# A change to a kernel

A Trainium2 kernel in Tile. Each change is traced through the code before it is run; then its result is given, and at the end why.

## The inputs

The reference program's inputs, by name, type and shape:

~~~text
L0_attn_a_hidden_states: float32 [2, 512, 512]
L0_attn_a_q_codes: int32 [512, 4096]
L0_attn_a_q_scales: float32 [4, 4096]
L0_attn_a_k_codes: int32 [512, 1024]
L0_attn_a_k_scales: float32 [4, 1024]
L0_attn_a_v_codes: int32 [512, 1024]
L0_attn_a_v_scales: float32 [4, 1024]
L0_attn_a_o_codes: int32 [4096, 512]
L0_attn_a_o_scales: float32 [32, 512]
L0_attn_b_Wq: float32 [512, 512]
L0_attn_b_Wk: float32 [512, 128]
L0_attn_b_Wv: float32 [512, 128]
L0_attn_b_Wo: float32 [512, 512]
L0_ffn_gate_w: float32 [8, 512]
L0_ffn_lora_A: float32 [8, 64, 512]
L0_ffn_lora_B: float32 [8, 512, 64]
~~~

## The kernel

This version passes the check below.

~~~python
from contextlib import ExitStack
import numpy as np
import concourse.bass as bass
import concourse.tile as tile
from concourse import mybir
from concourse.bass import ts
from concourse.masks import make_causal_mask, make_identity
from concourse._compat import with_exitstack
F32 = mybir.dt.float32
I32 = mybir.dt.int32
F32R = mybir.dt.float32r
AF = mybir.ActivationFunctionType
ALU = mybir.AluOpType
AX = mybir.AxisListType
PSUM = bass.MemoryType.PSUM
P = 128
B, S, DM = 2, 512, 512
NT = S // P
NC = DM // P
A_NH, A_NKV, A_HD = 32, 8, 128
A_G = A_NH // A_NKV
U = 512
B_NH, B_NKV, B_HD = 32, 8, 16
B_G = B_NH // B_NKV
STRIP = 32
NCH = B_NH // 4
NE, RANK = 8, 64
EPS = 1e-5
MASK = -1e30
@with_exitstack
def kernel_body(
    ctx: ExitStack,
    tc: tile.TileContext,
    x_in: bass.AP,
    q_codes: bass.AP,
    q_scales: bass.AP,
    k_codes: bass.AP,
    k_scales: bass.AP,
    v_codes: bass.AP,
    v_scales: bass.AP,
    o_codes: bass.AP,
    o_scales: bass.AP,
    wq_b: bass.AP,
    wkv_b: bass.AP,
    wo_b: bass.AP,
    gate_w: bass.AP,
    lora_a: bass.AP,
    lora_b: bass.AP,
    rope_a: bass.AP,
    rope_b: bass.AP,
    out: bass.AP,
):
    nc = tc.nc
    const = ctx.enter_context(tc.tile_pool(name="const", bufs=1))
    big = ctx.enter_context(tc.tile_pool(name="big", bufs=2))
    small = ctx.enter_context(tc.tile_pool(name="small", bufs=4))
    x = {}
    def load_x(which):
        for b in range(B):
            xb = big.tile([P, NT, DM], F32, tag="big", name=f"x_{which}_{b}")
            for t in range(NT):
                nc.sync.dma_start(xb[:, t, :], x_in[b, ts(t, P), :])
                x[b, t] = xb[:, t, :]
    load_x("a")
    ident = const.tile([P, P], F32, tag="ident", name="ident")
    make_identity(nc, ident)
    mask = const.tile([P, P], F32, tag="mask", name="mask")
    make_causal_mask(nc, mask, MASK)
    eps = const.tile([P, 1], F32, tag="eps", name="eps")
    nc.gpsimd.memset(eps, EPS)
    order = const.tile([P, NE], F32, tag="order", name="order")
    for e in range(NE):
        nc.gpsimd.memset(order[:, e : e + 1], float(NE - e))
    def norm_transposed(b, which, pool, tag, take=None):
        var = small.tile([P, NT, 2], F32, tag="mv", name=f"mv_{which}_{b}")
        for t in range(NT):
            st = small.tile([P, 6], F32, tag="st", name=f"st_{which}_{b}_{t}")
            nc.vector.bn_stats(st, x[b, t])
            nc.vector.bn_aggr(var[:, t, :], st)
        std = small.tile([P, NT], F32, tag="std", name=f"std_{which}_{b}")
        nc.scalar.activation(std, var[:, :, 1], AF.Sqrt, bias=eps)
        rstd = small.tile([P, NT], F32, tag="rstd", name=f"rstd_{which}_{b}")
        nc.vector.reciprocal(rstd, std)
        xT = None if take else xtp.tile([P, NC, S], F32, tag="xnT", name=f"xnT_{which}_{b}")
        for t in range(NT):
            xn = x[b, t] if take else lnp.tile([P, DM], F32, tag="xn", name=f"xn_{which}_{b}_{t}")
            nc.vector.tensor_scalar(
                xn, x[b, t], var[:, t, 0:1], rstd[:, t : t + 1], ALU.subtract, ALU.mult
            )
            pt = pool.tile([P, NC, P], F32, tag=tag, name=f"pxT_{which}_{b}_{t}")
            for c in range(NC):
                nc.tensor.transpose(pt[:, c, :], xn[:, ts(c, P)], ident)
            if take:
                take(t, pt)
            else:
                nc.scalar.copy(xT[:, :, ts(t, P)], pt)
        return xT
    with ExitStack() as actx:
        wpool = actx.enter_context(tc.tile_pool(name="w", bufs=4))
        wkvp = actx.enter_context(tc.tile_pool(name="wkv", bufs=2))
        xp = actx.enter_context(tc.tile_pool(name="xa", bufs=1))
        kvp = actx.enter_context(tc.tile_pool(name="kv", bufs=4))
        tabs = actx.enter_context(tc.tile_pool(name="tabs", bufs=1))
        rp = actx.enter_context(tc.tile_pool(name="rope", bufs=2))
        qtp = actx.enter_context(tc.tile_pool(name="qT", bufs=4))
        pp = actx.enter_context(tc.tile_pool(name="p", bufs=2))
        ptp = actx.enter_context(tc.tile_pool(name="pT", bufs=2))
        atp = actx.enter_context(tc.tile_pool(name="attnT", bufs=2))
        ps_mm = actx.enter_context(tc.tile_pool(name="ps_mm", bufs=2, space=PSUM))
        ps_sc = actx.enter_context(tc.tile_pool(name="ps_sc", bufs=2, space=PSUM))
        ps_tp = actx.enter_context(tc.tile_pool(name="ps_tp", bufs=2, space=PSUM))
        ps_o = actx.enter_context(tc.tile_pool(name="ps_o", bufs=2, space=PSUM))
        def own_scales(scales, rows, what):
            sc = rp.tile([P, P], F32, tag="own", name=f"rows_{what}")
            nc.sync.dma_start(sc[:rows], scales.rearrange("u (r d) -> (u r) d", d=P))
            tp = ps_tp.tile([P, P], F32, tag="tp", name=f"ps_s_{what}")
            nc.tensor.transpose(tp[:, :rows], sc[:rows], ident[:rows, :rows])
            own = tabs.tile([P, P], F32, tag=f"s{what}", name=f"s_{what}")
            nc.vector.tensor_copy(own[:, :rows], tp[:, :rows])
            return own
        def whole(codes, u, what, pool=wpool):
            cd = big.tile([P, NC * U], I32, tag="big", name=f"codes_{what}_{u}")
            nc.sync.dma_start(cd, codes[u])
            w = pool.tile([P, NC, U], F32R, tag="w", name=f"w_{what}_{u}")
            nc.scalar.activation(w.rearrange("p c n -> p (c n)"), cd, AF.Copy, bias=-8.0)
            return w
        def halves(src, hi, lo):
            nc.scalar.copy(hi, src)
            nc.vector.tensor_tensor(lo, src, hi.bitcast(F32), ALU.subtract)
        own = {
            "k": own_scales(k_scales, 2 * 4 * NC, "k"),
            "v": own_scales(v_scales, 2 * 4 * NC, "v"),
            "q": own_scales(q_scales, 8 * 4 * NC, "q"),
        }
        so = own_scales(o_scales, A_NH * NC, "o")
        tab = tabs.tile([P, 2, S], F32, tag="tab", name="tab")
        nc.sync.dma_start(tab, rope_a)
        tri = tabs.tile([P, S], F32, tag="tri", name="tri")
        nc.gpsimd.memset(tri[:, : S - P], 0.0)
        nc.gpsimd.tensor_copy(tri[:, S - P :], mask)
        xh, xl = {}, {}
        for b in range(B):
            xh[b] = xp.tile([P, NC, S], F32R, tag=f"xh{b}", name=f"xh_{b}")
            xl[b] = xp.tile([P, NC, S], F32R, tag=f"xl{b}", name=f"xl_{b}")
            norm_transposed(
                b, "a", ps_tp, "tp",
                lambda t, pt, b=b: halves(pt, xh[b][:, :, ts(t, P)], xl[b][:, :, ts(t, P)]),
            )
        acc = {b: xp.tile([P, NC, S], F32, tag=f"acc{b}", name=f"acc_{b}") for b in range(B)}
        def projected(kind, w, u, h, b, nm):
            r = rp.tile([P, S], F32, tag=f"r{kind}", name=f"r_{nm}")
            for c in range(NC):
                ps = ps_mm.tile([P, S], F32, tag="mm", name=f"ps_{nm}_{c}")
                nc.tensor.matmul(ps, w[:, c, ts(h, A_HD)], xh[b][:, c, :], start=True, stop=False)
                nc.tensor.matmul(ps, w[:, c, ts(h, A_HD)], xl[b][:, c, :], start=False, stop=True)
                n = (u * NC + c) * 4 + h
                s = own[kind][:, n : n + 1]
                if c == 0:
                    nc.scalar.activation(r, ps, AF.Copy, scale=s)
                else:
                    nc.vector.scalar_tensor_tensor(r, ps, s, r, ALU.mult, ALU.add)
                yield
            return r
        def rotated(dst, kind, w, u, h, b, nm):
            r = yield from projected(kind, w, u, h, b, nm)
            rs = rp.tile([P, S], F32, tag=f"rs{kind}", name=f"rs_{nm}")
            nc.vector.tensor_tensor(rs[0:64], r[64:128], tab[64:128, 1, :], ALU.mult)
            nc.vector.tensor_tensor(rs[64:128], r[0:64], tab[0:64, 1, :], ALU.mult)
            nc.gpsimd.tensor_tensor(r, r, tab[:, 0, :], ALU.mult)
            nc.gpsimd.tensor_tensor(dst, r, rs, ALU.add)
            yield
        def values_of(dst, w, u, h, b, nm):
            r = yield from projected("v", w, u, h, b, nm)
            tp = ps_tp.tile([P, NT, P], F32, tag="tp", name=f"tp_{nm}")
            for t in range(NT):
                nc.tensor.transpose(tp[:, t, :], r[:, ts(t, P)], ident)
            nc.scalar.copy(dst, tp)
            yield
        def softmaxed(prs, qT, kT, nm):
            for i in range(NT):
                n = (i + 1) * P
                if i % 2 == 0:
                    den = small.tile([P, 2], F32, tag="den", name=f"den_{nm}_{i}")
                sc = ps_sc.tile([P, S], F32, tag="sc", name=f"sc_{nm}_{i}")
                nc.tensor.matmul(sc[:, :n], qT[:, ts(i, P)], kT[:, :n], start=True, stop=True)
                nmx = small.tile([P, 1], F32, tag="nmx", name=f"nmx_{nm}_{i}")
                nc.vector.tensor_tensor_reduce(
                    sc[:, :n], sc[:, :n], tri[:, S - n :], -(A_HD**-0.5), 3e38,
                    ALU.add, ALU.min, nmx,
                )
                pr = pp.tile([P, n], F32, tag=f"p{i}", name=f"p_{nm}_{i}")
                nc.scalar.activation(
                    pr, sc[:, :n], AF.Exp, bias=nmx, scale=-1.0,
                    accum_out=den[:, i % 2 : i % 2 + 1],
                )
                prs.append(pr)
                if i % 2:
                    rden = small.tile([P, 2], F32, tag="rden", name=f"rden_{nm}_{i}")
                    nc.vector.reciprocal(rden, den)
                    for j in (i - 1, i):
                        nc.gpsimd.tensor_scalar(
                            prs[j], prs[j], rden[:, j % 2 : j % 2 + 1], 1.0, ALU.mult, ALU.mult
                        )
                yield
        def weighted(ah, al, prs, v, nm):
            pT = ptp.tile([P, NT, S], F32, tag="pT", name=f"pT_{nm}")
            for i in range(NT):
                tp = ps_tp.tile([P, NT, P], F32, tag="tp", name=f"tp_{nm}_{i}")
                for j in range(i + 1):
                    nc.tensor.transpose(tp[:, j, :], prs[i][:, ts(j, P)], ident)
                nc.scalar.copy(pT[:, 0 : i + 1, ts(i, P)], tp[:, 0 : i + 1, :])
                yield
            av = ps_tp.tile([P, S], F32, tag="tp", name=f"av_{nm}")
            for j in range(NT):
                nc.tensor.matmul(
                    av[:, j * P :], v[:, j, :], pT[:, j, j * P :], start=(j == 0), stop=(j == NT - 1)
                )
            halves(av, ah, al)
            yield
        def output(w, h, head, b, ah, al, nm):
            for n in range(NC):
                ps = ps_o.tile([P, S], F32, tag="o", name=f"ps_o_{nm}_{n}")
                nc.tensor.matmul(ps, w[:, h, ts(n, P)], ah, start=True, stop=False)
                nc.tensor.matmul(ps, w[:, h, ts(n, P)], al, start=False, stop=True)
                s, to = so[:, head * NC + n : head * NC + n + 1], acc[b][:, n, :]
                if head == 0:
                    nc.scalar.activation(to, ps, AF.Copy, scale=s)
                elif n == 0:
                    part = rp.tile([P, S], F32, tag="part", name=f"part_{nm}")
                    nc.scalar.activation(part, ps, AF.Copy, scale=s)
                    nc.gpsimd.tensor_tensor(to, to, part, ALU.add)
                else:
                    nc.vector.scalar_tensor_tensor(to, ps, s, to, ALU.mult, ALU.add)
                yield
        def in_turn(*stages):
            stages = list(stages)
            while stages:
                stages = [st for st in stages if next(st, stages) is not stages]
        kTs, vs, wkv = {}, {}, {}
        def keys_values(g):
            u, h = divmod(g, 4)
            if h == 0:
                wkv["k"] = whole(k_codes, u, "k", wkvp)
                wkv["v"] = whole(v_codes, u, "v", wkvp)
            for b in range(B):
                kTs[g, b] = kvp.tile([P, S], F32, tag="kT", name=f"kT_{g}_{b}")
                vs[g, b] = kvp.tile([P, NT, P], F32, tag="v", name=f"v_{g}_{b}")
                yield from rotated(kTs[g, b], "k", wkv["k"], u, h, b, f"k_{g}_{b}")
                yield from values_of(vs[g, b], wkv["v"], u, h, b, f"v_{g}_{b}")
        def some(stage, n):
            for _ in range(n):
                next(stage, None)
                yield
        in_turn(keys_values(0))
        units = [(g, b, h) for g in range(A_NKV) for b in range(B) for h in range(A_G)]
        wq, wo, qTs, prs, ats = {}, {}, {}, {}, {}
        for n in range(len(units) + 4):
            turn = []
            def at(lag):
                if 0 <= n - lag < len(units):
                    g, b, h = units[n - lag]
                    return (g, b, h, f"{g}_{b}_{h}")
            if at(3):
                g, b, h, nm = at(3)
                ats[g, b, h] = [
                    atp.tile([P, S], F32R, tag=f"a{k}", name=f"a{k}_{nm}") for k in "hl"
                ]
                turn.append(weighted(*ats[g, b, h], prs.pop((g, b, h)), vs[g, b], nm))
            if at(0):
                g, b, h, nm = at(0)
                if (b, h) == (0, 0):
                    wq[g] = whole(q_codes, g, "q")
                    wo[g] = whole(o_codes, g, "o")
                    more = keys_values(g + 1) if g + 1 < A_NKV else iter(())
                qTs[g, b, h] = qtp.tile([P, S], F32, tag="qT", name=f"qT_{nm}")
                turn.append(rotated(qTs[g, b, h], "q", wq[g], g, h, b, f"q_{nm}"))
            if at(4):
                g, b, h, nm = at(4)
                turn.append(output(wo[g], h, g * A_G + h, b, *ats.pop((g, b, h)), nm))
            if at(2):
                g, b, h, nm = at(2)
                prs[g, b, h] = []
                turn.append(softmaxed(prs[g, b, h], qTs.pop((g, b, h)), kTs[g, b], nm))
            turn.append(some(more, 3))
            in_turn(*turn)
        load_x("r")
        for b in range(B):
            for t in range(NT):
                tp = ps_tp.tile([P, NC, P], F32, tag="tp", name=f"px_{b}_{t}")
                for n in range(NC):
                    nc.tensor.transpose(tp[:, n, :], acc[b][:, n, ts(t, P)], ident)
                nc.vector.tensor_tensor(
                    x[b, t], x[b, t], tp.rearrange("p n f -> p (n f)"), ALU.add
                )
    xtp = ctx.enter_context(tc.tile_pool(name="xnT", bufs=2))
    lnp = ctx.enter_context(tc.tile_pool(name="ln", bufs=2))
    w2 = ctx.enter_context(tc.tile_pool(name="w2", bufs=1))
    gw = w2.tile([P, NC, NE], F32, tag="gw", name="gw")
    nc.sync.dma_start(gw, gate_w)
    la = w2.tile([P, NC, NE * RANK], F32, tag="la", name="la")
    nc.sync.dma_start(la, lora_a.rearrange("(c p) n -> p c n", p=P))
    lb = w2.tile([P, NC, DM], F32, tag="lb", name="lb")
    nc.sync.dma_start(lb, lora_b.rearrange("(c p) n -> p c n", p=P))
    wq2 = w2.tile([P, NC, DM], F32, tag="wq2", name="wq2")
    nc.sync.dma_start(wq2, wq_b.rearrange("(c p) n -> p c n", p=P))
    wkv2 = w2.tile([P, NC, 256], F32, tag="wkv2", name="wkv2")
    nc.sync.dma_start(wkv2, wkv_b.rearrange("(c p) n -> p c n", p=P))
    wo2 = w2.tile([P, B_G, DM], F32, tag="wo2", name="wo2")
    for kh in range(2):
        for s in range(4):
            nc.sync.dma_start(
                wo2[s * STRIP + kh * B_HD : s * STRIP + (kh + 1) * B_HD, :, :],
                wo_b[ts(kh * 4 + s, B_G * B_HD), :].rearrange("(g d) n -> d g n", d=B_HD),
            )
    tabb = w2.tile([P, NT, 4, B_HD], F32, tag="tabb", name="tabb")
    nc.sync.dma_start(tabb, rope_b)
    tri = w2.tile([P, S], F32, tag="tri", name="tri")
    nc.gpsimd.memset(tri[:, : S - P], 0.0)
    nc.gpsimd.tensor_copy(tri[:, S - P :], mask)
    qpads = [w2.tile([P, B_NH, STRIP], F32, tag=f"qpad{n}", name=f"qpad_{n}") for n in range(NT)]
    kpads = [w2.tile([P, B_NKV, STRIP], F32, tag=f"kpad{n}", name=f"kpad_{n}") for n in range(2)]
    vpads = [
        w2.tile([P, NT, 2, 4, STRIP], F32, tag=f"vpad{n}", name=f"vpad_{n}") for n in range(B)
    ]
    for pad in (*qpads, *kpads, *vpads):
        nc.gpsimd.memset(pad, 0.0)
    for pad in kpads:
        nc.gpsimd.memset(pad[:, :, B_HD : B_HD + 1], -1.0)
    pick = w2.tile([P, NCH, 4, NCH], F32, tag="pick", name="pick")
    nc.gpsimd.memset(pick, 0.0)
    for ch in range(NCH):
        nc.gpsimd.memset(pick[:, ch, :, ch : ch + 1], 1.0)
    temps = ctx.enter_context(tc.tile_pool(name="temps", bufs=4))
    gate = ctx.enter_context(tc.tile_pool(name="gate", bufs=1))
    bp = ctx.enter_context(tc.tile_pool(name="b", bufs=1))
    qtp = ctx.enter_context(tc.tile_pool(name="qT2", bufs=4))
    ptp = ctx.enter_context(tc.tile_pool(name="pT2", bufs=30))
    ps2 = ctx.enter_context(tc.tile_pool(name="ps2", bufs=6, space=PSUM))
    ps_nd = ctx.enter_context(tc.tile_pool(name="ps_nd", bufs=1, space=PSUM))
    def experts(b, which, store):
        xT = norm_transposed(b, which, ps2, "ps")
        nm = f"{which}_{b}"
        def st(tag, n=1):
            return gate.tile([P, NT, n], F32, tag=tag, name=f"{tag}_{nm}")
        def each(a):
            return a.to_broadcast([P, NT, NE])
        lg = ps2.tile([P, NT, NE], F32, tag="ps", name=f"lg_{nm}")
        for t in range(NT):
            for c in range(NC):
                nc.tensor.matmul(
                    lg[:, t, :], xT[:, c, ts(t, P)], gw[:, c, :], start=(c == 0), stop=(c == NC - 1)
                )
        mx, pr, den, rden = st("gmx"), st("gp", NE), st("gden"), st("grden")
        nc.vector.tensor_reduce(mx, lg, AX.X, ALU.max)
        nc.vector.tensor_tensor(pr, lg, each(mx), ALU.subtract)
        nc.scalar.activation(pr, pr, AF.Exp)
        nc.vector.tensor_reduce(den, pr, AX.X, ALU.add)
        nc.vector.reciprocal(rden, den)
        nc.vector.tensor_tensor(pr, pr, each(rden), ALU.mult)
        best, hot = [], []
        left = pr
        for n in range(2):
            m, key, km, oh = st(f"m{n}"), st(f"key{n}", NE), st(f"km{n}"), st(f"oh{n}", NE)
            nc.vector.tensor_reduce(m, left, AX.X, ALU.max)
            nc.vector.tensor_tensor(key, left, each(m), ALU.is_equal)
            nc.vector.tensor_tensor(
                key, key, order.unsqueeze(1).to_broadcast([P, NT, NE]), ALU.mult
            )
            nc.vector.tensor_reduce(km, key, AX.X, ALU.max)
            nc.vector.tensor_tensor(oh, key, each(km), ALU.is_equal)
            best.append(m)
            hot.append(oh)
            if n == 0:
                left = st("left", NE)
                nc.vector.scalar_tensor_tensor(left, oh, -2.0, pr, ALU.mult, ALU.add)
        tot, rtot, w = st("tot"), st("rtot"), st("gw", NE)
        nc.vector.tensor_tensor(tot, best[0], best[1], ALU.add)
        nc.vector.reciprocal(rtot, tot)
        nc.vector.tensor_tensor(w, hot[0], hot[1], ALU.add)
        nc.vector.tensor_tensor(w, w, pr, ALU.mult)
        nc.vector.tensor_tensor(w, w, each(rtot), ALU.mult)
        we = []
        for t in range(NT):
            wt = temps.tile([P, NE, RANK], F32, tag="t", name=f"we_{nm}_{t}")
            nc.gpsimd.tensor_copy(wt, w[:, t, :].unsqueeze(2).to_broadcast([P, NE, RANK]))
            we.append(wt.rearrange("p e r -> p (e r)"))
        hT = xtp.tile([P, NC, S], F32, tag="xnT", name=f"hT_{nm}")
        for er in range(NC):
            ph = ps2.tile([P, S], F32, tag="ps", name=f"ph_{nm}_{er}")
            for c in range(NC):
                nc.tensor.matmul(
                    ph, la[:, c, ts(er, P)], xT[:, c, :], start=(c == 0), stop=(c == NC - 1)
                )
            nc.scalar.copy(hT[:, er, :], ph)
        for er in range(NC):
            tp = ps2.tile([P, NT, P], F32, tag="ps", name=f"wT_{nm}_{er}")
            for t in range(NT):
                nc.tensor.transpose(tp[:, t, :], we[t][:, ts(er, P)], ident)
            nc.vector.tensor_tensor(
                hT[:, er, :], hT[:, er, :], tp.rearrange("p t n -> p (t n)"), ALU.mult
            )
        for t in range(NT):
            py = ps2.tile([P, DM], F32, tag="ps", name=f"py_{nm}_{t}")
            for c in range(NC):
                nc.tensor.matmul(
                    py, hT[:, c, ts(t, P)], lb[:, c, :], start=(c == 0), stop=(c == NC - 1)
                )
            nc.vector.tensor_tensor(x[b, t], x[b, t], py, ALU.add)
            if store:
                nc.sync.dma_start(out[b, ts(t, P), :], x[b, t])
    def rope_heads(pad, ps, nh, t, first, nm):
        hd = B_HD // 2
        src = ps.rearrange("p (h d) -> p h d", d=B_HD)
        rc = temps.tile([P, B_NH, B_HD], F32, tag="t", name=f"rc_{nm}")
        rs = temps.tile([P, B_NH, B_HD], F32, tag="t", name=f"rs_{nm}")
        cos, sin = tabb[:, t, first : first + 1, :], tabb[:, t, first + 1 : first + 2, :]
        nc.vector.tensor_tensor(rc[:, :nh], src, cos.to_broadcast([P, nh, B_HD]), ALU.mult)
        for to, of in ((0, hd), (hd, 0)):
            nc.vector.tensor_tensor(
                rs[:, :nh, to : to + hd],
                src[:, :, of : of + hd],
                sin[:, :, to : to + hd].to_broadcast([P, nh, hd]),
                ALU.mult,
            )
        nc.gpsimd.tensor_tensor(pad[:, :, :B_HD], rc[:, :nh], rs[:, :nh], ALU.add)
    def attention_b(b):
        xT = norm_transposed(b, "b", ps2, "ps")
        kT = bp.tile([P, 2, S], F32, tag="kT", name=f"kT_b_{b}")
        v = vpads[b]
        for t in range(NT):
            nm = f"b_{b}_{t}"
            qpad, kpad = qpads[t], kpads[t % 2]
            pq = ps2.tile([P, DM], F32, tag="ps", name=f"pq_{nm}")
            for c in range(NC):
                nc.tensor.matmul(
                    pq, xT[:, c, ts(t, P)], wq2[:, c, :], start=(c == 0), stop=(c == NC - 1)
                )
            rope_heads(qpad, pq, B_NH, t, 2, f"q{nm}")
            pkv = ps2.tile([P, DM], F32, tag="ps", name=f"pkv_{nm}")
            for c in range(NC):
                nc.tensor.matmul(
                    pkv[:, :256], xT[:, c, ts(t, P)], wkv2[:, c, :], start=(c == 0), stop=(c == NC - 1)
                )
            rope_heads(kpad, pkv[:, 0:128], B_NKV, t, 0, f"k{nm}")
            for kh in range(2):
                nc.scalar.copy(
                    v[:, t, kh, :, kh * B_HD : (kh + 1) * B_HD],
                    pkv[:, 128 + kh * 64 : 192 + kh * 64].rearrange("p (s d) -> p s d", d=B_HD),
                )
            tp = ps2.tile([P, 2, P], F32, tag="ps", name=f"tpk_{nm}")
            kf = kpad.rearrange("p h d -> p (h d)")
            for c in range(2):
                nc.tensor.transpose(tp[:, c, :], kf[:, ts(c, P)], ident)
            nc.scalar.copy(kT[:, :, ts(t, P)], tp)
        def transposed(g, which):
            qT = qtp.tile([P, 2, S], F32, tag="qT", name=f"qT_b_{b}_{g}_{which}")
            for kh in range(2):
                tp = ps2.tile([P, NT, P], F32, tag="ps", name=f"tpq_b_{b}_{g}_{kh}_{which}")
                ch = kh * B_G + g
                for t in range(NT):
                    qf = qpads[t].rearrange("p h d -> p (h d)")
                    nc.tensor.transpose(tp[:, t, :], qf[:, ts(ch, P)], ident)
                nc.scalar.copy(qT[:, kh, :], tp.rearrange("p t q -> p (t q)"))
            return qT
        def maxima(g, qT):
            for i, khs in ((3, (0,)), (3, (1,)), (2, (0,)), (2, (1,)), (1, (0, 1)), (0, (0, 1))):
                n = (i + 1) * P
                for s in range(4):
                    sc = ps2.tile([P, S], F32, tag="ps", name=f"sc_b_{b}_{g}_{i}_{khs[0]}_{s}")
                    for m, kh in enumerate(khs):
                        nc.tensor.matmul(
                            sc[:, m * n : (m + 1) * n],
                            qT[s * STRIP : s * STRIP + B_HD, kh, ts(i, P)],
                            kT[s * STRIP : s * STRIP + B_HD, kh, :n],
                            start=True,
                            stop=True,
                        )
                    for m, kh in enumerate(khs):
                        one = sc[:, m * n : (m + 1) * n]
                        head = (kh * B_G + g) * 4 + s
                        nc.vector.tensor_tensor_reduce(
                            one, one, tri[:, S - n :], 1.0, -3e38, ALU.add, ALU.max,
                            qpads[i][:, head, B_HD : B_HD + 1],
                        )
                    yield
        def probabilities(g, qT, pTs):
            for j, khs in ((0, (0,)), (0, (1,)), (1, (0,)), (1, (1,)), (2, (0, 1)), (3, (0, 1))):
                n = S - j * P
                for s in (2, 3, 0, 1):
                    st = ps2.tile([P, S], F32, tag="ps", name=f"st_b_{b}_{g}_{j}_{khs[0]}_{s}")
                    pT = ptp.tile([P, S], F32, tag="pT", name=f"pT_b_{b}_{g}_{j}_{khs[0]}_{s}")
                    for m, kh in enumerate(khs):
                        nc.tensor.matmul(
                            st[:, m * n : (m + 1) * n],
                            kT[s * STRIP : s * STRIP + B_HD + 1, kh, ts(j, P)],
                            qT[s * STRIP : s * STRIP + B_HD + 1, kh, j * P :],
                            start=True,
                            stop=True,
                        )
                    w = n * len(khs)
                    nc.scalar.activation(pT[:, :w], st[:, :w], AF.Exp)
                    diag = pT[:, :w].rearrange("p (m n) -> p m n", n=n)[:, :, :P]
                    nc.gpsimd.affine_select(
                        diag, diag, [[0, len(khs)], [1, P]], ALU.is_ge, 0.0,
                        base=0, channel_multiplier=-1,
                    )
                    for m, kh in enumerate(khs):
                        pTs[j, kh, s] = pT[:, m * n : (m + 1) * n]
                    yield
        def values(g, pTs, den, num):
            for j in range(NT):
                for kh in range(2):
                    ch = kh * B_G + g
                    first, last = j == kh == 0, j == NT - 1 and kh == 1
                    for s in range(4):
                        nc.tensor.matmul(
                            num[ts(s, STRIP), j * P :], v[:, j, kh, s, :], pTs[j, kh, s],
                            start=first, stop=last,
                        )
                    for s in range(4):
                        nc.tensor.matmul(
                            den[ts(s, STRIP), j * P :],
                            pick[:, ch].rearrange("p r c -> p (r c)"),
                            pTs[j, kh, s],
                            start=first and g == 0,
                            stop=last and g == B_G - 1,
                        )
                    yield
        den = ps_nd.tile([P, S], F32, tag="den", name=f"den_b_{b}")
        oNs = []
        qT = transposed(0, "m")
        for _ in maxima(0, qT):
            pass
        due = iter(())
        for g in range(B_G):
            qT = transposed(g, "p")
            pTs = {}
            steps = [probabilities(g, qT, pTs)]
            if g + 1 < B_G:
                steps.insert(0, maxima(g + 1, transposed(g + 1, "m")))
            n = 0
            while steps:
                for step in list(steps):
                    if next(step, steps) is steps:
                        steps.remove(step)
                n += 1
                if n % 3 == 0:
                    next(due, None)
            for _ in due:
                pass
            num = ps_nd.tile([P, S], F32, tag="num", name=f"num_b_{b}_{g}")
            oN = bp.tile([P, S], F32, tag=f"oN{g}", name=f"oN_b_{b}_{g}")
            def rest(g=g, pTs=pTs, num=num, oN=oN):
                yield from values(g, pTs, den, num)
                nc.scalar.copy(oN, num)
            oNs.append(oN)
            due = rest()
        for _ in due:
            pass
        rden = bp.tile([P, S], F32, tag="rden", name=f"rden_b_{b}")
        nc.vector.reciprocal(rden, den)
        for g in range(B_G):
            rb = temps.tile([P, S], F32, tag="t", name=f"rb_b_{b}_{g}")
            nc.vector.stream_shuffle(rb, rden, [kh * B_G + g for kh in range(2) for _ in range(B_HD)])
            nc.vector.tensor_tensor(oNs[g], oNs[g], rb, ALU.mult)
        for i in range(NT):
            po = ps2.tile([P, DM], F32, tag="ps", name=f"po_{b}_{i}")
            for g in range(B_G):
                nc.tensor.matmul(
                    po, oNs[g][:, ts(i, P)], wo2[:, g, :], start=(g == 0), stop=(g == B_G - 1)
                )
            nc.vector.tensor_tensor(x[b, i], x[b, i], po, ALU.add)
    experts(0, "f1", False)
    attention_b(0)
    experts(1, "f1", False)
    attention_b(1)
    experts(0, "f2", True)
    experts(1, "f2", True)
def _rope_a():
    f4 = np.float32
    inv = (f4(1.0) / f4(10000.0) ** (np.arange(0, A_HD, 2, dtype=f4) / f4(A_HD))).astype(f4)
    f = np.arange(S, dtype=f4)[:, None] * inv[None, :]
    cos, sin = np.cos(f.astype(np.float64)).T, np.sin(f.astype(np.float64)).T
    c, s = np.concatenate([cos, cos]), np.concatenate([sin, -sin])
    return np.ascontiguousarray(np.stack([c, s], axis=1).astype(f4))
def _rope_b():
    f4 = np.float32
    theta, factor, hi, lo, length = f4(500000.0), f4(32.0), f4(4.0), f4(1.0), f4(1024.0)
    idx = np.arange(0, B_HD, 2, dtype=f4) / f4(B_HD)
    freq = (f4(1.0 / (2.0 * np.pi)) * theta ** (-idx)).astype(f4)
    low, high = f4(1.0 / 1024.0), f4(4.0 / 1024.0)
    scaled = np.where(freq < low, freq / factor, freq)
    smooth = np.clip((length * freq - lo) / (hi - lo), f4(0.0), f4(1.0))
    mid = (f4(1.0) - smooth) * (freq / factor) + smooth * freq
    freq = np.where((freq >= low) & (freq <= high), mid, scaled).astype(f4)
    phase = (f4(2.0 * np.pi) * np.arange(S, dtype=f4))[:, None] * freq[None, :]
    cos, sin = np.cos(phase.astype(np.float64)), np.sin(phase.astype(np.float64))
    c, s = np.concatenate([cos, cos], axis=1), np.concatenate([-sin, sin], axis=1)
    scale = B_HD**-0.5
    tab = np.stack([c, s, c * scale, s * scale], axis=1).astype(f4)
    return np.ascontiguousarray(tab.reshape(NT, P, 4, B_HD).transpose(1, 0, 2, 3))
def _codes_in(codes, split):
    a = codes.reshape(NC, P, -1, U)
    if split:
        a = a.reshape(NC, P, -1, 4, A_HD // 2, 2).swapaxes(4, 5)
    return a.reshape(NC, P, -1, U).transpose(2, 1, 0, 3).reshape(-1, P, NC * U)
def _scales_in(scales, split):
    a = scales
    if split:
        a = a.reshape(NC, -1, 4, A_HD // 2, 2).swapaxes(3, 4)
    return a.reshape(NC, -1, U).transpose(1, 0, 2).reshape(-1, NC * U)
def kernel(**inputs):
    import concourse.bacc as _bacc
    from concourse.bass_utils import run_bass_kernel_spmd as _run
    a = {name: np.asarray(v) for name, v in inputs.items()}
    pa, pb, pf = "L0_attn_a_", "L0_attn_b_", "L0_ffn_"
    laid = {"x": a[pa + "hidden_states"]}
    for w in "qkv":
        laid[w + "_codes"] = _codes_in(a[f"{pa}{w}_codes"], w != "v")
        laid[w + "_scales"] = _scales_in(a[f"{pa}{w}_scales"], w != "v")
    laid["o_codes"] = (
        a[pa + "o_codes"].reshape(A_NKV, A_G, P, DM).transpose(0, 2, 1, 3).reshape(A_NKV, P, A_G * DM)
    )
    laid["o_scales"] = a[pa + "o_scales"].reshape(A_NKV, A_G * DM)
    laid["wq_b"] = (
        a[pb + "Wq"].reshape(DM, 2, 4, B_G, B_HD).transpose(0, 1, 3, 2, 4).reshape(DM, DM)
    )
    laid["wkv_b"] = np.concatenate([a[pb + "Wk"], a[pb + "Wv"]], axis=1)
    laid["wo_b"] = a[pb + "Wo"]
    laid["gate_w"] = a[pf + "gate_w"].reshape(NE, NC, P).transpose(2, 1, 0)
    laid["lora_a"] = a[pf + "lora_A"].reshape(NE * RANK, DM).T
    laid["lora_b"] = a[pf + "lora_B"].transpose(0, 2, 1).reshape(NE * RANK, DM)
    laid["rope_a"] = _rope_a()
    laid["rope_b"] = _rope_b()
    nc = _bacc.Bacc("TRN2", target_bir_lowering=False, num_devices=1)
    arrays, args = {}, []
    for name, v in laid.items():
        v = np.ascontiguousarray(v)
        arrays[f"in_{name}_dram"] = v
        args.append(
            nc.dram_tensor(
                f"in_{name}_dram", v.shape, mybir.dt.from_np(v.dtype), kind="ExternalInput"
            ).ap()
        )
    args.append(nc.dram_tensor("out_0_dram", (B, S, DM), F32, kind="ExternalOutput").ap())
    with tile.TileContext(nc) as tc:
        kernel_body(tc, *args)
    r = _run(nc, [arrays], core_ids=[0])
    return r.results[0]["out_0_dram"]
~~~

## The check

Each version is built for the chip and then run in the instruction-level simulator with its race detector on. The run must end, and the outputs must be finite and agree with the reference within bounds. A version can fail by a data race, a semaphore race, a deadlock, NaN or inf, wrong values, a read of memory that it has not written, or a refusal by the build. The simulator fills memory that was never written with NaN and refuses most reads of bytes that still belong to an earlier tile. Tile gives a tile its slot at its first write; tiles of one tag take their slots in the order in which the code first writes them, while other ready work may be reordered; a deadlock over slots is found when the kernel is built. The race detector takes semaphore waits and drains, with what follows from them, as order. Queue order serves between TensorE's matmuls and transposes, except in the row-tile case below; on another engine it does not order a compute instruction's write after an earlier compute instruction's read, whatever the distance. It also counts as data races, when nothing orders them, two engines on one PSUM bank and 32-partition quadrant, reads included; two matmuls from different row tiles of one tiling mode into one bank and quadrant; and two Pool instructions in which different Q7 cores both read or both write the same 16 partitions, the cores being counted from each operand's start partition. A wait on an engine's compute instruction covers its earlier compute instructions. Most reads of SBUF or PSUM bytes last written under another tensor's name are refused, padding included.

## Change 1, to the kernel above

~~~diff
--- before.py
+++ after.py
@@ -293,7 +293,6 @@
                     x[b, t], x[b, t], tp.rearrange("p n f -> p (n f)"), ALU.add
                 )
     xtp = ctx.enter_context(tc.tile_pool(name="xnT", bufs=2))
-    lnp = ctx.enter_context(tc.tile_pool(name="ln", bufs=2))
     w2 = ctx.enter_context(tc.tile_pool(name="w2", bufs=1))
     gw = w2.tile([P, NC, NE], F32, tag="gw", name="gw")
     nc.sync.dma_start(gw, gate_w)
@@ -317,34 +316,63 @@
     tri = w2.tile([P, S], F32, tag="tri", name="tri")
     nc.gpsimd.memset(tri[:, : S - P], 0.0)
     nc.gpsimd.tensor_copy(tri[:, S - P :], mask)
-    qpads = [w2.tile([P, B_NH, STRIP], F32, tag=f"qpad{n}", name=f"qpad_{n}") for n in range(NT)]
+    qpads = {
+        (b, t): w2.tile([P, B_NH, STRIP], F32, tag=f"qpad{b}{t}", name=f"qpad_{b}_{t}")
+        for b in range(B)
+        for t in range(NT)
+    }
     kpads = [w2.tile([P, B_NKV, STRIP], F32, tag=f"kpad{n}", name=f"kpad_{n}") for n in range(2)]
     vpads = [
         w2.tile([P, NT, 2, 4, STRIP], F32, tag=f"vpad{n}", name=f"vpad_{n}") for n in range(B)
     ]
-    for pad in (*qpads, *kpads, *vpads):
+    for pad in (*qpads.values(), *kpads, *vpads):
         nc.gpsimd.memset(pad, 0.0)
     for pad in kpads:
         nc.gpsimd.memset(pad[:, :, B_HD : B_HD + 1], -1.0)
-    pick = w2.tile([P, NCH, 4, NCH], F32, tag="pick", name="pick")
+    pick = w2.tile([P, B * NCH, 2, B * NCH], F32, tag="pick", name="pick")
     nc.gpsimd.memset(pick, 0.0)
-    for ch in range(NCH):
-        nc.gpsimd.memset(pick[:, ch, :, ch : ch + 1], 1.0)
+    for n in range(B * NCH):
+        nc.gpsimd.memset(pick[:, n, :, n : n + 1], 1.0)
     temps = ctx.enter_context(tc.tile_pool(name="temps", bufs=4))
+    wep = ctx.enter_context(tc.tile_pool(name="we", bufs=2))
     gate = ctx.enter_context(tc.tile_pool(name="gate", bufs=1))
     bp = ctx.enter_context(tc.tile_pool(name="b", bufs=1))
     qtp = ctx.enter_context(tc.tile_pool(name="qT2", bufs=4))
-    ptp = ctx.enter_context(tc.tile_pool(name="pT2", bufs=30))
-    ps2 = ctx.enter_context(tc.tile_pool(name="ps2", bufs=6, space=PSUM))
+    ptp = ctx.enter_context(tc.tile_pool(name="pT2", bufs=12))
+    ps_sc = ctx.enter_context(tc.tile_pool(name="ps_sc2", bufs=4, space=PSUM))
     ps_nd = ctx.enter_context(tc.tile_pool(name="ps_nd", bufs=1, space=PSUM))
+    ps_x = ctx.enter_context(tc.tile_pool(name="ps_x", bufs=2, space=PSUM))
+    def norm_parts(b, which):
+        var = small.tile([P, NT, 2], F32, tag="mv", name=f"mv_{which}_{b}")
+        for t in range(NT):
+            st = small.tile([P, 6], F32, tag="st", name=f"st_{which}_{b}_{t}")
+            nc.vector.bn_stats(st, x[b, t])
+            nc.vector.bn_aggr(var[:, t, :], st)
+        std = small.tile([P, NT], F32, tag="std", name=f"std_{which}_{b}")
+        nc.scalar.activation(std, var[:, :, 1], AF.Sqrt, bias=eps)
+        rstd = small.tile([P, NT], F32, tag="rstd", name=f"rstd_{which}_{b}")
+        nc.vector.reciprocal(rstd, std)
+        yield
+        xT = xtp.tile([P, NC, S], F32, tag="xnT", name=f"xnT_{which}_{b}")
+        for t in range(NT):
+            xn = temps.tile([P, DM], F32, tag="t", name=f"xn_{which}_{b}_{t}")
+            nc.vector.tensor_scalar(
+                xn, x[b, t], var[:, t, 0:1], rstd[:, t : t + 1], ALU.subtract, ALU.mult
+            )
+            pt = ps_x.tile([P, NC, P], F32, tag="x", name=f"pxT_{which}_{b}_{t}")
+            for c in range(NC):
+                nc.tensor.transpose(pt[:, c, :], xn[:, ts(c, P)], ident)
+            nc.scalar.copy(xT[:, :, ts(t, P)], pt)
+            yield
+        return xT
     def experts(b, which, store):
-        xT = norm_transposed(b, which, ps2, "ps")
+        xT = yield from norm_parts(b, which)
         nm = f"{which}_{b}"
         def st(tag, n=1):
             return gate.tile([P, NT, n], F32, tag=tag, name=f"{tag}_{nm}")
         def each(a):
             return a.to_broadcast([P, NT, NE])
-        lg = ps2.tile([P, NT, NE], F32, tag="ps", name=f"lg_{nm}")
+        lg = ps_x.tile([P, NT, NE], F32, tag="x", name=f"lg_{nm}")
         for t in range(NT):
             for c in range(NC):
                 nc.tensor.matmul(
@@ -357,6 +385,7 @@
         nc.vector.tensor_reduce(den, pr, AX.X, ALU.add)
         nc.vector.reciprocal(rden, den)
         nc.vector.tensor_tensor(pr, pr, each(rden), ALU.mult)
+        yield
         best, hot = [], []
         left = pr
         for n in range(2):
@@ -379,32 +408,33 @@
         nc.vector.tensor_tensor(w, hot[0], hot[1], ALU.add)
         nc.vector.tensor_tensor(w, w, pr, ALU.mult)
         nc.vector.tensor_tensor(w, w, each(rtot), ALU.mult)
-        we = []
-        for t in range(NT):
-            wt = temps.tile([P, NE, RANK], F32, tag="t", name=f"we_{nm}_{t}")
-            nc.gpsimd.tensor_copy(wt, w[:, t, :].unsqueeze(2).to_broadcast([P, NE, RANK]))
-            we.append(wt.rearrange("p e r -> p (e r)"))
-        hT = xtp.tile([P, NC, S], F32, tag="xnT", name=f"hT_{nm}")
+        hT = bp.tile([P, NC, S], F32, tag="hT", name=f"hT_{nm}")
         for er in range(NC):
-            ph = ps2.tile([P, S], F32, tag="ps", name=f"ph_{nm}_{er}")
+            ph = ps_x.tile([P, S], F32, tag="x", name=f"ph_{nm}_{er}")
             for c in range(NC):
                 nc.tensor.matmul(
                     ph, la[:, c, ts(er, P)], xT[:, c, :], start=(c == 0), stop=(c == NC - 1)
                 )
+                if c % 2:
+                    yield
             nc.scalar.copy(hT[:, er, :], ph)
-        for er in range(NC):
-            tp = ps2.tile([P, NT, P], F32, tag="ps", name=f"wT_{nm}_{er}")
-            for t in range(NT):
-                nc.tensor.transpose(tp[:, t, :], we[t][:, ts(er, P)], ident)
-            nc.vector.tensor_tensor(
-                hT[:, er, :], hT[:, er, :], tp.rearrange("p t n -> p (t n)"), ALU.mult
-            )
         for t in range(NT):
-            py = ps2.tile([P, DM], F32, tag="ps", name=f"py_{nm}_{t}")
+            we = wep.tile([P, NE, RANK], F32, tag="we", name=f"we_{nm}_{t}")
+            nc.gpsimd.tensor_copy(we, w[:, t, :].unsqueeze(2).to_broadcast([P, NE, RANK]))
+            wef = we.rearrange("p e r -> p (e r)")
+            tp = ps_x.tile([P, NC, P], F32, tag="x", name=f"wT_{nm}_{t}")
+            for er in range(NC):
+                nc.tensor.transpose(tp[:, er, :], wef[:, ts(er, P)], ident)
+            nc.vector.tensor_tensor(hT[:, :, ts(t, P)], hT[:, :, ts(t, P)], tp, ALU.mult)
+            yield
+        for t in range(NT):
+            py = ps_x.tile([P, DM], F32, tag="x", name=f"py_{nm}_{t}")
             for c in range(NC):
                 nc.tensor.matmul(
                     py, hT[:, c, ts(t, P)], lb[:, c, :], start=(c == 0), stop=(c == NC - 1)
                 )
+                if c % 2:
+                    yield
             nc.vector.tensor_tensor(x[b, t], x[b, t], py, ALU.add)
             if store:
                 nc.sync.dma_start(out[b, ts(t, P), :], x[b, t])
@@ -423,20 +453,23 @@
                 ALU.mult,
             )
         nc.gpsimd.tensor_tensor(pad[:, :, :B_HD], rc[:, :nh], rs[:, :nh], ALU.add)
-    def attention_b(b):
-        xT = norm_transposed(b, "b", ps2, "ps")
-        kT = bp.tile([P, 2, S], F32, tag="kT", name=f"kT_b_{b}")
+    kTs = {}
+    def projections(b):
+        xT = yield from norm_parts(b, "b")
+        kT = kTs[b] = bp.tile([P, 2, S], F32, tag=f"kT{b}", name=f"kT_b_{b}")
         v = vpads[b]
         for t in range(NT):
             nm = f"b_{b}_{t}"
-            qpad, kpad = qpads[t], kpads[t % 2]
-            pq = ps2.tile([P, DM], F32, tag="ps", name=f"pq_{nm}")
+            kpad = kpads[t % 2]
+            pq = ps_x.tile([P, DM], F32, tag="x", name=f"pq_{nm}")
             for c in range(NC):
                 nc.tensor.matmul(
                     pq, xT[:, c, ts(t, P)], wq2[:, c, :], start=(c == 0), stop=(c == NC - 1)
                 )
-            rope_heads(qpad, pq, B_NH, t, 2, f"q{nm}")
-            pkv = ps2.tile([P, DM], F32, tag="ps", name=f"pkv_{nm}")
+                if c % 2:
+                    yield
+            rope_heads(qpads[b, t], pq, B_NH, t, 2, f"q{nm}")
+            pkv = ps_x.tile([P, DM], F32, tag="x", name=f"pkv_{nm}")
             for c in range(NC):
                 nc.tensor.matmul(
                     pkv[:, :256], xT[:, c, ts(t, P)], wkv2[:, c, :], start=(c == 0), stop=(c == NC - 1)
@@ -447,26 +480,34 @@
                     v[:, t, kh, :, kh * B_HD : (kh + 1) * B_HD],
                     pkv[:, 128 + kh * 64 : 192 + kh * 64].rearrange("p (s d) -> p s d", d=B_HD),
                 )
-            tp = ps2.tile([P, 2, P], F32, tag="ps", name=f"tpk_{nm}")
+            yield
+            tp = ps_x.tile([P, 2, P], F32, tag="x", name=f"tpk_{nm}")
             kf = kpad.rearrange("p h d -> p (h d)")
             for c in range(2):
                 nc.tensor.transpose(tp[:, c, :], kf[:, ts(c, P)], ident)
             nc.scalar.copy(kT[:, :, ts(t, P)], tp)
-        def transposed(g, which):
-            qT = qtp.tile([P, 2, S], F32, tag="qT", name=f"qT_b_{b}_{g}_{which}")
-            for kh in range(2):
-                tp = ps2.tile([P, NT, P], F32, tag="ps", name=f"tpq_b_{b}_{g}_{kh}_{which}")
-                ch = kh * B_G + g
-                for t in range(NT):
-                    qf = qpads[t].rearrange("p h d -> p (h d)")
-                    nc.tensor.transpose(tp[:, t, :], qf[:, ts(ch, P)], ident)
-                nc.scalar.copy(qT[:, kh, :], tp.rearrange("p t q -> p (t q)"))
-            return qT
-        def maxima(g, qT):
+            yield
+    def transposed(b, g, which):
+        qT = qtp.tile([P, 2, S], F32, tag="qT", name=f"qT_b_{b}_{g}_{which}")
+        for kh in range(2):
+            tp = ps_x.tile([P, NT, P], F32, tag="x", name=f"tpq_b_{b}_{g}_{kh}_{which}")
+            ch = kh * B_G + g
+            for t in range(NT):
+                qf = qpads[b, t].rearrange("p h d -> p (h d)")
+                nc.tensor.transpose(tp[:, t, :], qf[:, ts(ch, P)], ident)
+            nc.scalar.copy(qT[:, kh, :], tp.rearrange("p t q -> p (t q)"))
+        return qT
+    items = [(0, 0), (0, 1), (1, 0), (0, 2), (1, 1), (0, 3), (1, 2), (1, 3)]
+    STEPS, LEAD, HELD = 12, 15, 2
+    qTm, qTp, nums, oNs, dens = {}, {}, {}, {}, {}
+    den = ps_nd.tile([P, S], F32, tag="den", name="den_b")
+    def maxima():
+        for b, g in items:
+            qT, kT = qTm.pop((b, g)), kTs[b]
             for i, khs in ((3, (0,)), (3, (1,)), (2, (0,)), (2, (1,)), (1, (0, 1)), (0, (0, 1))):
                 n = (i + 1) * P
                 for s in range(4):
-                    sc = ps2.tile([P, S], F32, tag="ps", name=f"sc_b_{b}_{g}_{i}_{khs[0]}_{s}")
+                    sc = ps_sc.tile([P, S], F32, tag="sc", name=f"sc_b_{b}_{g}_{i}_{khs[0]}_{s}")
                     for m, kh in enumerate(khs):
                         nc.tensor.matmul(
                             sc[:, m * n : (m + 1) * n],
@@ -480,14 +521,18 @@
                         head = (kh * B_G + g) * 4 + s
                         nc.vector.tensor_tensor_reduce(
                             one, one, tri[:, S - n :], 1.0, -3e38, ALU.add, ALU.max,
-                            qpads[i][:, head, B_HD : B_HD + 1],
+                            qpads[b, i][:, head, B_HD : B_HD + 1],
                         )
                     yield
-        def probabilities(g, qT, pTs):
+    due = []
+    def probabilities():
+        for b, g in items:
+            qT, kT = qTp.pop((b, g)), kTs[b]
+            pTs = {}
             for j, khs in ((0, (0,)), (0, (1,)), (1, (0,)), (1, (1,)), (2, (0, 1)), (3, (0, 1))):
                 n = S - j * P
                 for s in (2, 3, 0, 1):
-                    st = ps2.tile([P, S], F32, tag="ps", name=f"st_b_{b}_{g}_{j}_{khs[0]}_{s}")
+                    st = ps_sc.tile([P, S], F32, tag="sc", name=f"st_b_{b}_{g}_{j}_{khs[0]}_{s}")
                     pT = ptp.tile([P, S], F32, tag="pT", name=f"pT_b_{b}_{g}_{j}_{khs[0]}_{s}")
                     for m, kh in enumerate(khs):
                         nc.tensor.matmul(
@@ -506,76 +551,100 @@
                     )
                     for m, kh in enumerate(khs):
                         pTs[j, kh, s] = pT[:, m * n : (m + 1) * n]
+                    if s == 1:
+                        for kh in khs:
+                            pT4 = [pTs.pop((j, kh, r)) for r in range(4)]
+                            due.append(lambda a=(b, g, j, kh, pT4): weighted_b(*a))
+                            due.append(lambda a=(b, g, j, kh, pT4): summed(*a))
                     yield
-        def values(g, pTs, den, num):
-            for j in range(NT):
-                for kh in range(2):
-                    ch = kh * B_G + g
-                    first, last = j == kh == 0, j == NT - 1 and kh == 1
-                    for s in range(4):
-                        nc.tensor.matmul(
-                            num[ts(s, STRIP), j * P :], v[:, j, kh, s, :], pTs[j, kh, s],
-                            start=first, stop=last,
-                        )
-                    for s in range(4):
-                        nc.tensor.matmul(
-                            den[ts(s, STRIP), j * P :],
-                            pick[:, ch].rearrange("p r c -> p (r c)"),
-                            pTs[j, kh, s],
-                            start=first and g == 0,
-                            stop=last and g == B_G - 1,
-                        )
-                    yield
-        den = ps_nd.tile([P, S], F32, tag="den", name=f"den_b_{b}")
-        oNs = []
-        qT = transposed(0, "m")
-        for _ in maxima(0, qT):
-            pass
-        due = iter(())
-        for g in range(B_G):
-            qT = transposed(g, "p")
-            pTs = {}
-            steps = [probabilities(g, qT, pTs)]
-            if g + 1 < B_G:
-                steps.insert(0, maxima(g + 1, transposed(g + 1, "m")))
-            n = 0
-            while steps:
-                for step in list(steps):
-                    if next(step, steps) is steps:
-                        steps.remove(step)
-                n += 1
-                if n % 3 == 0:
-                    next(due, None)
-            for _ in due:
-                pass
-            num = ps_nd.tile([P, S], F32, tag="num", name=f"num_b_{b}_{g}")
-            oN = bp.tile([P, S], F32, tag=f"oN{g}", name=f"oN_b_{b}_{g}")
-            def rest(g=g, pTs=pTs, num=num, oN=oN):
-                yield from values(g, pTs, den, num)
-                nc.scalar.copy(oN, num)
-            oNs.append(oN)
-            due = rest()
-        for _ in due:
-            pass
-        rden = bp.tile([P, S], F32, tag="rden", name=f"rden_b_{b}")
-        nc.vector.reciprocal(rden, den)
+    def weighted_b(b, g, j, kh, pT):
+        first, last = j == kh == 0, j == NT - 1 and kh == 1
+        if first:
+            nums[b, g] = ps_nd.tile([P, S], F32, tag="num", name=f"num_b_{b}_{g}")
+        for s in range(4):
+            nc.tensor.matmul(
+                nums[b, g][ts(s, STRIP), j * P :], vpads[b][:, j, kh, s, :], pT[s],
+                start=first, stop=last,
+            )
+        if last:
+            oNs[b, g] = bp.tile([P, S], F32, tag=f"oN{b}{g}", name=f"oN_b_{b}_{g}")
+            nc.scalar.copy(oNs[b, g], nums.pop((b, g)))
+    def summed(b, g, j, kh, pT):
+        one = pick[:, b * NCH + kh * B_G + g].rearrange("p r c -> p (r c)")
+        start = j == kh == 0 and (b, g) in (items[0], items[6])
+        stop = j == NT - 1 and kh == 1 and (b, g) in (items[5], items[7])
+        for s in range(4):
+            nc.tensor.matmul(
+                den[ts(s, STRIP), j * P :], one, pT[s], start=start, stop=stop
+            )
+        if stop:
+            dens[b] = bp.tile([P, S], F32, tag=f"dens{b}", name=f"dens_b_{b}")
+            if b == 0:
+                nc.scalar.copy(dens[b], den)
+            else:
+                nc.vector.tensor_tensor(dens[b], dens[0], den, ALU.add)
+    def output_b(b):
+        rden = temps.tile([P, S], F32, tag="t", name=f"rden_b_{b}")
+        nc.vector.reciprocal(rden, dens[b])
+        yield
         for g in range(B_G):
             rb = temps.tile([P, S], F32, tag="t", name=f"rb_b_{b}_{g}")
-            nc.vector.stream_shuffle(rb, rden, [kh * B_G + g for kh in range(2) for _ in range(B_HD)])
-            nc.vector.tensor_tensor(oNs[g], oNs[g], rb, ALU.mult)
+            rows = [b * NCH + kh * B_G + g for kh in range(2) for _ in range(B_HD)]
+            nc.vector.stream_shuffle(rb, rden, rows)
+            nc.vector.tensor_tensor(oNs[b, g], oNs[b, g], rb, ALU.mult)
+            yield
         for i in range(NT):
-            po = ps2.tile([P, DM], F32, tag="ps", name=f"po_{b}_{i}")
+            po = ps_x.tile([P, DM], F32, tag="x", name=f"po_{b}_{i}")
             for g in range(B_G):
                 nc.tensor.matmul(
-                    po, oNs[g][:, ts(i, P)], wo2[:, g, :], start=(g == 0), stop=(g == B_G - 1)
-                )
+                    po, oNs[b, g][:, ts(i, P)], wo2[:, g, :], start=(g == 0), stop=(g == B_G - 1)
+                )
+                if g % 2:
+                    yield
             nc.vector.tensor_tensor(x[b, i], x[b, i], po, ALU.add)
-    experts(0, "f1", False)
-    attention_b(0)
-    experts(1, "f1", False)
-    attention_b(1)
-    experts(0, "f2", True)
-    experts(1, "f2", True)
+    def run(*stages):
+        stages = list(stages)
+        while stages:
+            stages = [st for st in stages if next(st, stages) is not stages]
+    def chain(*stages):
+        for st in stages:
+            yield from st
+    run(experts(0, "f1", False))
+    run(experts(1, "f1", False), projections(0))
+    side = projections(1)
+    ms, ps = maxima(), probabilities()
+    total = len(items) * STEPS
+    col = 0.0
+    for step in range(total + LEAD):
+        for lead in (0, 2):
+            k, at = divmod(step + lead, STEPS)
+            if at == 0 and k < len(items) and (lead or step == 0):
+                qTm[items[k]] = transposed(*items[k], "m")
+        k, at = divmod(step - STEPS, STEPS)
+        if at == 1 and 0 <= k < len(items):
+            qTp[items[k]] = transposed(*items[k], "p")
+        for _ in range(2):
+            if step < total:
+                next(ms)
+            if LEAD <= step:
+                next(ps)
+        col += 4 / 3
+        while col >= 1:
+            col -= 1
+            if len(due) > HELD:
+                due.pop(0)()
+        if len(due) > 16:
+            due.pop(0)()
+        for _ in range(2):
+            next(side, None)
+        if step == LEAD + 6 * STEPS + 2:
+            while due:
+                due.pop(0)()
+            run(side)
+            side = chain(output_b(0), experts(0, "f2", True))
+    while due:
+        due.pop(0)()
+    run(side, chain(output_b(1), experts(1, "f2", True)))
 def _rope_a():
     f4 = np.float32
     inv = (f4(1.0) / f4(10000.0) ** (np.arange(0, A_HD, 2, dtype=f4) / f4(A_HD))).astype(f4)
~~~

### Trace

1. The diff, hunk by hunk.
 - Pool `ln` goes. `qpads` becomes eight tiles keyed `(b, t)`. `pick` becomes `[P, 16, 2, 16]`.
 - New pool `we` (2 slots). `pT2` goes from 30 to 12. PSUM pools are now `ps_sc2` (4), `ps_nd` (tags `den`, `num`, 1 each) and `ps_x` (2).
 - `norm_parts`, `experts`, `projections` and `output_b` become generators over tag `x`. `hT` moves to `bp`, and the expert weights are transposed per `t`.
 - `maxima` and `probabilities` run over eight `items` of both batches. `due` holds closures for `weighted_b` and `summed`.
 - One `den` serves both batches, evacuated into `dens[0]` and `dens[1]`. `output_b` takes the reciprocal and shuffles rows `b * NCH + kh * B_G + g`.
 - A driver loop runs 111 steps.

2. Is any name left dangling? `norm_transposed` names `lnp` and `xtp` only where `take` is absent, and its only remaining call passes a lambda. That closes it.

3. Does SBUF fit? Bytes per partition, small tiles padded to 32:
 - const 1088, small 896, big 16384, xnT 16384.
 - w2: 128 + 3·8192 + 4096 + 8192 + 1024 + 2048 + 32768 + 2048 + 8192 + 2048 = 85120.
 - temps 8192, we 4096, gate 1184.
 - b: kT 8192 + oN 16384 + dens 4096 + hT 8192 = 36864.
 - qT2 16384, pT2 24576.
 
 The total is 211168. The Trainium skill's SBUF page gives about 208 KiB usable, so about 1,700 bytes remain. PSUM uses 4 + 2 + 2 = 8 banks, exactly all of them.

4. Are the generators fed in time?
 - `projections(1)` has 5 + 4·4 = 21 yields, so 22 calls at two per step end it at step 10. The first use of `qpads[1, t]` is `transposed(1, 0, "m")` at step 22 (22 + 2 = 24).
 - `maxima` yields 24 per item, 192 in all. `next(ms)` is called 2·96 = 192 times, so no StopIteration arises. Item k starts at step 12k, and its `qTm` is made at 12k − 2 (step 0 for k = 0).
 - `qTp` for item k is made at step 12k + 13, after its maxima end at 12k + 11 and before `probabilities` begins it at 12k + 15. The last call is at step 110, also number 192.
 - Tag `qT` holds at most 3 live tiles of 4 slots.

5. Can tag `x` or the one-slot tags lock up?
 - Each generator holds at most one `x` tile over a yield (`ph`, `py`, `pq` or `po`). Two interleaved stages, or one stage beside `transposed`, therefore need two slots, which exist.
 - `experts(0, "f2")` and `experts(1, "f2")` would be dangerous if interleaved, since `hT` and the gate tags have one slot. The side chain set at step 89 has 13 yields in `output_b(0)` and 26 in `experts`, so it needs 40 calls. Steps 90 to 110 give 42. It is exhausted before the final `run`, and the two experts do not overlap.

6. Are 12 `pT` slots enough? With r = step − 15, groups of four tiles finish at odd r. They push 2, 2, 2, 2, 4, 4 closures per item. Pops come 1, 1, 2 while more than `HELD` remain.
 - At the end of r = 11 six closures are left, and at r = 15 five: one of group 5, two of group 6, two of group 7.
 - At r = 16 group 8 asks for its first slots before group 5's last `summed` is emitted, so the code order wants more than 12.
 - That `summed` reads only `pick` and old `pT` tiles and writes `den`. It depends on nothing of group 8 and takes no slot, so it is ready work that may move ahead while the `Exp` write waits. The wait is finite.

7. Are the accumulation flags right?
 - For `num`, `first` is j = kh = 0 and covers all 512 columns in each of the four quadrants. Later matmuls add. `due` is FIFO, and `weighted_b` of the next item waits for the single `num` slot after the copy.
 - For `den`, start falls on items[0] = (0,0) and items[6] = (1,2), and stop on items[5] = (0,3) and items[7] = (1,3). The Trainium skill's PSUM page says `first_mm` clears bits over the bank and written quadrants. Each restart writes all columns of all four quadrants at j = 0, so no stale sum remains.
 - The dependency on `den` puts the copy into `dens[0]` before the restart.
 - At step 89, r = 74 is inside item 6. The flush runs every closure of items 0 to 5, so `dens[0]` and all four `oNs[0, g]` exist when `output_b(0)` begins.

8. What does each row of `dens[0]` hold? `pick[:, n]` flattens to 32 columns r·16 + c, one where c = n. A `summed` call adds the probability sum to rows n and n + 16 of a strip, and adds 0 to the other rows.
 - Calls before the stop: (0,0), (0,1), (1,0), (0,2), (1,1), (0,3).
 - Batch 0 gives n = 0 to 7. Batch 1 with g = 0, 1 gives n = 8, 9, 12, 13.
 - n = 10, 11, 14, 15 belong to (1,2) and (1,3), which come later.
 
 Rows 10, 11, 14, 15, 26, 27, 30, 31 of every strip are written, so this is no uninitialised read, and each holds exactly 0.0: a sum of 0 times a finite probability.

9. Are those zero rows used? `nc.scalar.copy(dens[b], den)` copies all 128 partitions. Then `nc.vector.reciprocal(rden, dens[b])` in `output_b(0)` takes 1/x over all of them, and 1/0 is inf in eight rows of each strip, all 512 columns. The old `pick` of `[P, 8, 4, 8]` repeated eight live channels four times, so each row had a positive sum.
 `stream_shuffle` then reads the whole of `rden` but selects rows kh·4 + g ≤ 7 for b = 0. `rb`, `oNs` and the output stay finite. The inf is in an instruction's result on the way, on every schedule.

10. Is batch 1 sound? `dens[1] = dens[0] + den`: rows 8, 9, 12, 13 come from the first part and rows 10, 11, 14, 15 from the second. Rows 0 to 7 keep their batch 0 sums. All are positive, so that reciprocal is finite. The operands are one PSUM and one SBUF tensor, which is legal on VectorE.

11. Remaining places. The per-`t` expert multiply pairs `tp[:, er, :]` with `hT[:, er, ts(t, P)]`, the same product as before. Every pad is memset under its own name before its rope write, and the `qpads` maxima columns of other heads do not overlap the chunk being transposed.

12. Weighing. Space, slots, generator counts and final values close. One certain fault stays: the reciprocal of `dens[0]` over rows not yet summed makes inf in `rden_b_0`. The final numbers do not use it, so the forecast rests on the check counting inf on the way. The tight `pT` slots are a lesser doubt.

Verdict before the run: it produces NaN or inf (chance of passing: 27 in 100).

### Result

The version produced NaN or inf.

~~~text
NonfiniteError: rden_b_0_10636 has 16384 nonfinite elements, 25%
~~~

## Trying a fix

Step 9 found this fault. `rden_b_0` has 16384 nonfinite elements: 32 zero rows times 512 columns, a quarter of the tile. The repair can be to invert only summed rows. Shuffling `dens[b]` first does so without an invented floor. The same lines serve `output_b(1)`.

~~~diff
--- before.py
+++ after.py
@@ -585,11 +585,9 @@
                 nc.vector.tensor_tensor(dens[b], dens[0], den, ALU.add)
     def output_b(b):
-        rden = temps.tile([P, S], F32, tag="t", name=f"rden_b_{b}")
-        nc.vector.reciprocal(rden, dens[b])
-        yield
         for g in range(B_G):
             rb = temps.tile([P, S], F32, tag="t", name=f"rb_b_{b}_{g}")
             rows = [b * NCH + kh * B_G + g for kh in range(2) for _ in range(B_HD)]
-            nc.vector.stream_shuffle(rb, rden, rows)
+            nc.vector.stream_shuffle(rb, dens[b], rows)
+            nc.vector.reciprocal(rb, rb)
             nc.vector.tensor_tensor(oNs[b, g], oNs[b, g], rb, ALU.mult)
             yield
~~~

For batch 0 the shuffle picks rows 0 to 7 and for batch 1 rows 8 to 15 of each strip, all positive sums, so each reciprocal is finite and equals the value selected before. One `temps` tile and one yield go, so the side chain needs 39 calls of the 42 and no space is added. The build had already accepted the `pT` slots. The remaining doubt is a fault in the later part, such as the restart of `den`, which the stop had hidden. Chance of passing: 88 in 100.

The patched version passed the check.

The run confirms that the shuffled rows hold nonzero, finite sums and that the inf hid no second fault that the check finds; the patched version was not run on a chip. The patch cures the fault: no unfed row is inverted any more. It gives up the single reciprocal per batch, since `nc.vector.reciprocal(rb, rb)` runs four times for each, and keeps the merged `den` and the rest of the change.

## Why change 1 failed

The deciding rule comes from the check and the message: nonfinite elements of a tile that an instruction reads, as `stream_shuffle` reads the whole of `rden`, can fail even if it selects none of them. `rows` selects only 0 to 7 for batch 0, so by the code only the checker objects and a chip's output would be unharmed (not run). Before the change, `pick` had eight channels repeated four times and `den` was per batch, so every row had a positive sum.

The trace in hindsight. The forecast before the first run was right. Steps 8 and 9 decided it, and the space total of 211168 bytes recounts the same. Step 6 is false in its pop order. `col` is a float, so three additions of `4 / 3` with the subtractions between them give 1.9999999999999998, not 2, and the double pop slips one step: from r = 0 the pops come 2, 1, 1. Six closures are still left at r = 11, but four, not five, at r = 15: two of group 6 and two of group 7. Group 5's last `summed` is therefore emitted before group 8 asks for slots, and the code order never wants more than 12 `pT` slots. Step 6's conclusion of no deadlock holds, but it does not need the builder to move the late `summed` ahead of the waiting `Exp` write. The failing version was already built and simulated, so a slot deadlock was excluded; the patched version keeps the 12 slots and the pop order. The doubt in step 12, whether inf in unselected rows counts, is settled by the message.

To carry over. When accumulators of several batches are merged into one tile and evacuated part-way, list which rows have been fed at each evacuation, and check every full-tile reciprocal against the rows still zero, even if later selection drops them.
